# A change to a kernel

A Trainium2 kernel in raw Bass. Each change is traced through the code before it is run; then its result is given, and at the end why.

## The inputs

From the reference program:

~~~python
kernel_name = 'mk_gps_d1_gnn_r8_dc9ed9'
~~~

The reference program's inputs, by name, type and shape:

~~~text
x: float32 [6250, 256]
src: int32 [100000]
dst: int32 [100000]
L0_gnn_W: float32 [256, 256]
L0_gnn_b: float32 [256]
L0_mix_wq: float32 [256, 256]
L0_mix_bq: float32 [256]
L0_mix_wk: float32 [256, 256]
L0_mix_bk: float32 [256]
L0_mix_wv: float32 [256, 256]
L0_mix_bv: float32 [256]
L0_mix_wo: float32 [256, 256]
L0_mix_bo: float32 [256]
L0_ffn_gate_w: float32 [256, 8]
L0_ffn_gate_b: float32 [8]
L0_ffn_w1: float32 [8, 256, 1024]
L0_ffn_b1: float32 [8, 1024]
L0_ffn_w2: float32 [8, 1024, 256]
L0_ffn_b2: float32 [8, 256]
~~~

## The kernel

This version passes the check below. Parts that the changes do not touch are left out, as marked.

~~~python
from contextlib import ExitStack
import concourse.bass as bass
from concourse import mybir
F32 = mybir.dt.float32
F16 = mybir.dt.float16
I32 = mybir.dt.int32
ALU = mybir.AluOpType
ACT = mybir.ActivationFunctionType
AX = mybir.AxisListType.X
P = 128
D = 256
DK = D // P
HEADS = 8
HD = D // HEADS
HB = P // HD
N = 6250
NT = -(-N // P)
LAST = N - (NT - 1) * P
E = 100000
EC = -(-E // P)
G = 4
RQ = 4
RING = RQ * G
EB = -(-EC // RING)
EQ = EB * RQ
PACK = 256
ECP = EB * RING
EBLK = -(-ECP // P)
OQ = 4
EARLY = 3
NB = 4
NX = 8
F = 1024
FC = F // P
CAP = 977
SLOTS = 1024
JOBS = SLOTS // P
LO = 2048.0
ROW = D + 4
C_RSTD, C_NMR, C_PRB, C_TOK = D, D + 1, D + 2, D + 3
RB = 4
AFTER = 2
JB = 4
BIG = 1.0e6
EPS = 1e-5
PAD_DST = 100000.0
def gps_block(nc, x, src, dst, gnn_w, gnn_b, wq, bq, wk, bk, wv, bv, wo, bo,
              gate_w, gate_b, w1, b1, w2, b2, out):
    table = nc.dram_tensor("table", [NT * P, 2 * D], F16).ap()
    normed_t = nc.dram_tensor("normed_t", [NT, P, DK * P], F32).ap()
    rows = nc.dram_tensor("rows", [NX * SLOTS, ROW], F32).ap()
    rows_t = rows.rearrange("(s p) d -> s p d", p=P)
    x_t = x[0:(NT - 1) * P, :].rearrange("(t p) d -> t p d", p=P)
    out_t = out[0:(NT - 1) * P, :].rearrange("(t p) d -> t p d", p=P)
    with ExitStack() as ctx:
        def sb(name, shape, dt=F32):
            return ctx.enter_context(nc.sbuf_tensor(name, shape, dt))
        def bank(name):
            return ctx.enter_context(nc.psum_tensor(name, [P, 512], F32))
        def sem(name):
            return ctx.enter_context(nc.semaphore(name))
# ... lines 62 to 73 left out
        bos = sb("bos", [P, D])
# ... lines 75 to 85 left out
        eps = sb("eps", [P, 1])
# ... lines 87 to 99 left out
        words = spans[0:1, 0, :]
# ... lines 101 to 105 left out
        ring32 = gathered[:, :, :].rearrange("p a b -> p (a b)").bitcast(F32)
# ... lines 107 to 121 left out
        xtin = dif[:, 0:2, :]
        xres = dif[:, 2:4, :]
        qr, qe, qt, ahi = xn[:, 0, :], xn[:, 1, :], xn[:, 2, :], xn[:, 3, :]
        rden = sb("rden", [P, HEADS])
        o_sb, ot = kvw[:, 0, :], kvw[:, 1, :]
        deg = sb("deg", [P, 4])
        agg, agt = kvw[:, 2, :], kvw[:, 3, :]
        xb = kk[:, :]
        rows_sb = sb("rows_sb", [P, RB, ROW])
        row_at = sb("row_at", [P, RB], I32)
        x2 = wkv[:, 0, 0:D]
        x2t = wkv[:, 0, D:2 * D]
        lg = sb("lg", [P, 6, NX])
        sc = sb("sc", [P, 12])
        oh16 = sb("oh16", [P, NX], F16)
        cnt16 = sb("cnt16", [P, NX], F16)
        rn = sb("rn", [P, 2])
        tok = sb("tok", [P, 1])
        jrow = ring32[:, 0:JB * ROW].rearrange("p (a d) -> p a d", a=JB)
        y = ring32[:, JB * ROW:JB * ROW + 3 * D].rearrange("p (a d) -> p a d", a=3)
        empty = ring32[:, 0:ROW]
        xj, xjt = xn[:, 0, :], xn[:, 1, :]
        fin = wkv[:, 1, :].rearrange("p (a d) -> p a d", a=2)
        jtok = sb("jtok", [P, 2], I32)
        pA = bank("pA")
        pD = bank("pD")
        pT = bank("pT")
        pQ = bank("pQ")
        pH0 = bank("pH0")
        pH1 = bank("pH1")
        pY = bank("pY")
        pS = bank("pS")
        names = """w_edge w_qkv w_big consts iota_ok ident_ok
          e_src e_dst e_padded e_f32 e_ps e_copied e_bound e_bt e_lohi e_rowps e_row e_newps e_new e_baseps spans_ok idx_ok row_stored row_free fin_free
          x_in ln_stats ln_std ln_xn ln_hi ln_dif ln_lo xt_ps xt_sb kv_ps kb_ok v_ok ke_ok kk_ok
          kv_used kv_sum kvm_ok kvm_z rows_z rows_init
          slots relayed oh_slots oh_ready agg_done
          xt_in xr_in xb_ok q_ps qe_ok qt_ok att_ps o_ok ot_ps ot_sb dg_ok ahi_ok agg_ok agt_ps agt_sb x1_ps x1_ok
          st_ok ln2_ok sd_ok nm_ok x2_ok x2t_ps x2t_sb lg_ps nmx_ok ex_ok oh_ok pos_ps row_ok row_st scat_done
          tile_c y_used j_ready j_free xj_ok xjt_ps xjt_sb h0_ps h1_ps h0_sb h1_sb y_ps fin_ok fin_sc dve_c
          place_c agg_c att_c x1_c route_c route2_c
          sp_hold act_hold dve_hold pool_hold pe_hold""".split()
        S = {n: sem(n) for n in names}
        landed = [sem(f"landed{j}") for j in range(RQ)]
        j_in = [sem(f"j_in{b}") for b in range(JB)]
        xt_st = [sem(f"xt_st{b}") for b in range(NB)]
        tab_st = [sem(f"tab_st{b}") for b in range(NB)]
        block = ctx.enter_context(nc.Block())
        class Chain:
            def __init__(self, eng, s, at=0):
                self.eng, self.s, self.n, self.at = eng, s, 0, at
            def __call__(self, ins):
                ins.then_inc(self.s, 1)
                self.n += 1
                self.eng.wait_ge(self.s, self.at + self.n)
            def mark(self, ins):
                ins.then_inc(self.s, 1)
                self.n += 1
            def wait(self):
                self.eng.wait_ge(self.s, self.at + self.n)
        def hold(eng, name):
            eng.sem_inc(S[name], 1)
        def xin_f(a):
            g = ring32[:, 2 * NB * D:4 * NB * D]
            return g[:, a * EBLK * P:(a + 1) * EBLK * P].rearrange("p (b e) -> p b e", e=P)
        @block.sync
        def _(sp):
# ... lines 189 to 206 left out
            with nc.allow_non_contiguous_dma(reason="per-partition bias columns"):
                sp.dma_start(bqs[:, :], bq.rearrange("(k p) -> p k", p=P)).then_inc(S["w_qkv"], 16)
            def load(i, nb, rows_n):
                t0 = i * NB
                if nb == NB:
                    sp.dma_start(xin[:, i % 2, :, :], x_t[bass.ds(t0, NB), :, :].rearrange("t p d -> p t d")).then_inc(S["x_in"], 16)
                else:
                    sp.dma_start(xin[0:rows_n, i % 2, 0, :], x[(NT - 1) * P:N, :]).then_inc(S["x_in"], 16)
# ... lines 215 to 221 left out
            def store_t(i, j):
                t = i * NB + j
                sp.wait_ge(S["xt_sb"], t + 1)
                hold(sp, "sp_hold")
                sp.dma_start(normed_t[bass.ds(t, 1), :, :].rearrange("t p n -> p (t n)"), xt[:, j, :]).then_inc(xt_st[j], 16)
            def store_tab(i, j):
                t = i * NB + j
                sp.wait_ge(S["ln_lo"], t + 1)
                hold(sp, "sp_hold")
                sp.dma_start(tab_v[bass.ds(t, 1), :, :].rearrange("t p d -> p (t d)"), trow[:, j, :]).then_inc(tab_st[j], 16)
            def batch(i, nb, ahead):
                if ahead:
# ... lines 234 to 258 left out
            for t in range(2):
                sp.dma_start(xtin[:, t, :], normed_t[t, :, :]).then_inc(S["xt_in"], 16)
                sp.wait_ge(S["xt_in"], 16 * (t + 1))
            sp.dma_start(xres[:, 0, :], x_t[0, :, :]).then_inc(S["xr_in"], 16)
            sp.wait_ge(S["xr_in"], 16)
            def node_io(t, ahead):
                if ahead >= 1:
                    sp.wait_ge(S["q_ps"], t + 1)
                    hold(sp, "sp_hold")
                    sp.dma_start(xtin[:, t % 2, :], normed_t[bass.ds(t + 2, 1), :, :].rearrange("t p n -> p (t n)")).then_inc(S["xt_in"], 16)
                    hold(sp, "sp_hold")
                sp.wait_ge(S["xb_ok"], t + 1)
                hold(sp, "sp_hold")
                if ahead >= 1:
                    sp.dma_start(xres[:, (t + 1) % 2, :], x_t[bass.ds(t + 1, 1), :, :].rearrange("t p d -> p (t d)")).then_inc(S["xr_in"], 16)
                else:
                    sp.dma_start(xres[0:LAST, (t + 1) % 2, :], x[(NT - 1) * P:N, :]).then_inc(S["xr_in"], 16)
                sp.wait_ge(S["x1_ok"], t + 1)
                hold(sp, "sp_hold")
                sp.dma_start(out_t[bass.ds(t, 1), :, :].rearrange("t p d -> p (t d)"), rows_sb[:, t % RB, 0:D]).then_inc(S["row_st"], 16)
                sp.wait_ge(S["row_st"], t * 16 + 16)
                sp.sem_inc(S["row_stored"], 1)
                if ahead >= 1:
                    sp.wait_ge(S["xt_in"], t * 16 + 48)
                    hold(sp, "sp_hold")
                sp.wait_ge(S["xr_in"], t * 16 + 32)
                hold(sp, "sp_hold")
            with sp.Fori(0, NT - 2) as t:
                node_io(t, 2)
            node_io(NT - 2, 0)
            sp.wait_ge(S["x1_ok"], NT)
            sp.dma_start(out[(NT - 1) * P:N, :], rows_sb[0:LAST, (NT - 1) % RB, 0:D]).then_inc(S["row_st"], 16)
            sp.wait_ge(S["row_st"], 16 * NT)
            sp.wait_ge(S["scat_done"], 16 * (NT + 1))
            def load_rows(j, b):
                sp.dma_start(jrow[:, b, :], rows_t[bass.ds(j, 1), :, :].rearrange("t p d -> p (t d)")).then_inc(j_in[b], 16)
            def report(i, b):
                sp.wait_ge(j_in[b], i * 16 + 16)
                hold(sp, "sp_hold")
                sp.sem_inc(S["j_ready"], 1)
            for b in range(JB):
                load_rows(b, b)
            for b in range(JB - 1):
                report(0, b)
            with sp.Fori(0, NX * JOBS // JB - 1) as i:
                for b in range(JB):
                    sp.wait_ge(S["j_free"], i * JB + b + 1)
# ... lines 306 to 309 left out
                    else:
                        report(i + 1, b - 1)
            report(NX * JOBS // JB - 1, JB - 1)
            sp.wait_ge(S["fin_sc"], 16 * NX * JOBS)
        @block.gpsimd
        def _(g):
            edges = xin[:, :, :, :].rearrange("p a b c -> p (a b c)").bitcast(I32)
            g.memset(edges[:, 0:1024], int(PAD_DST)).then_inc(S["e_padded"], 1)
            g.memset(edges[:, 1024:2048], 0).then_inc(S["e_padded"], 1)
            g.iota(iota_i[:, :], [[1, P]], base=0, channel_multiplier=0).then_inc(S["iota_ok"], 1)
            g.iota(chunk_i[:, :], [[P, EBLK]], base=0, channel_multiplier=1).then_inc(S["iota_ok"], 1)
            g.memset(ident[:, :], 0.0).then_inc(S["consts"], 1)
            g.memset(tri[:, :], 1.0).then_inc(S["consts"], 1)
            g.memset(c16[:, 1:4, :], 1.0).then_inc(S["consts"], 1)
            g.memset(zero16, 0.0).then_inc(S["consts"], 1)
            g.memset(eps[:, :], EPS).then_inc(S["consts"], 1)
            g.memset(vv[:, :, :, :], 1.0).then_inc(S["consts"], 1)
            g.wait_ge(S["consts"], 6)
            g.affine_select(out=ident[:, :], in_=ident[:, :], compare_op=ALU.not_equal, fill=1.0, base=0,
                            pattern=[[-1, P]], channel_multiplier=1).then_inc(S["ident_ok"], 1)
            g.affine_select(out=tri[:, :], in_=tri[:, :], compare_op=ALU.is_ge, fill=0.0, base=0,
                            pattern=[[1, P]], channel_multiplier=-1).then_inc(S["ident_ok"], 1)
            def remainder(t, j):
                g.wait_ge(S["ln_hi"], t + 1)
                g.tensor_tensor(dif[:, j, :], xn[:, j, :], trow[:, j, 0:D], ALU.subtract).then_inc(S["ln_dif"], 1)
            with g.Fori(0, NT // NB) as i:
                for j in range(NB):
                    remainder(i * NB + j, j)
            remainder(NT - 1, 0)
            g.wait_ge(S["rows_z"], 1)
            g.dma_start(rows_t.rearrange("s p d -> p s d"), empty.rearrange("p (a d) -> p a d", a=1).broadcast_to([P, NX * JOBS, ROW])).then_inc(S["scat_done"], 16)
            g.wait_ge(S["scat_done"], 16)
            def scatter(t):
                g.wait_ge(S["scat_done"], t * 16 + 16)
                g.sem_inc(S["row_free"], 1)
                g.wait_ge(S["row_ok"], t + 1)
                hold(g, "pool_hold")
                def send(b):
                    g.indirect_dma_start(rows[:, :], bass.IndirectOffsetOnAxis(ap=row_at[:, b:b + 1], axis=0), rows_sb[:, b, :], None,
                                         bounds_check=NX * SLOTS - 1, oob_is_err=False).then_inc(S["scat_done"], 16)
                with g.If(t % RB < RB // 2):
                    with g.If(t % RB < 1):
                        send(0)
                    with g.Else():
                        send(1)
                    g.sem_inc(S["pool_hold"], 1)
                with g.Else():
                    with g.If(t % RB < RB - 1):
                        send(2)
                    with g.Else():
                        send(3)
                    g.sem_inc(S["pool_hold"], 1)
                g.sem_inc(S["pool_hold"], 1)
            for b in range(NB):
                g.wait_ge(tab_st[b], 16 * len(range(b, NT, NB)))
                g.wait_ge(xt_st[b], 16 * len(range(b, NT, NB)))
            g.wait_ge(S["spans_ok"], 1)
            ends = [g.value_load(rounds, min_val=EB, max_val=EB * NT)]
            def load_end(reg, t):
                g.load(reg, words[0:1, bass.ds(t, 1)])
                w = g.snap(reg)
                g.reg_mov(reg, w // PACK + w % PACK)
                g.reg_add(reg, reg, -1)
            def events(tile, tend, f):
                with g.While(lambda: g.snap(tend) < f - (RQ - 1)):
                    scatter(g.snap(tile))
                    g.reg_add(tile, tile, 1)
                    load_end(tend, g.snap(tile) + AFTER)
                g.sem_inc(S["pool_hold"], 1)
            def gather(i, s, tile=None, tend=None):
                first = isinstance(i, int) and i == 0
                f = i * RQ + s
                if s % 2 == 0:
                    g.tensor_copy(idx[:, s * G:(s + 2) * G], src_t[:, bass.ds((i % EB) * RING + s * G, 2 * G)]).then_inc(S["idx_ok"], 1)
                    g.wait_ge(S["idx_ok"], i * 2 + s // 2 + 1)
                    hold(g, "pool_hold")
                if not first:
                    events(tile, tend, f)
                g.wait_ge(S["slots"], f + 1)
                hold(g, "pool_hold")
                for j in range(s * G, (s + 1) * G):
                    g.indirect_dma_start(gathered[:, j, :], None, table[:, :],
                                         bass.IndirectOffsetOnAxis(ap=idx[:, j:j + 1], axis=0)).then_inc(landed[s], 16)
                if not (first and s == 0):
                    g.wait_ge(landed[(s - 1) % RQ], (i + 1) * 16 * G if s > 0 else i * 16 * G)
# ... lines 395 to 417 left out
        def _(a):
# ... lines 419 to 425 left out
            def std_(i, nb):
                a.wait_ge(S["ln_stats"], i + 1)
                a.activation(std[:, 0:nb], mv[:, 0:nb, 1], ACT.Sqrt, bias=eps[:, 0:1]).then_inc(S["ln_std"], 1)
            def high(i, j, fresh=False):
                a.wait_ge(S["ln_xn"], i * NB + j + 1)
                if not fresh:
                    a.sem_inc(S["act_hold"], 1)
                    a.wait_ge(tab_st[j], i * 16)
                a.activation(trow[:, j, 0:D], xn[:, j, :], ACT.Copy).then_inc(S["ln_hi"], 1)
            def low(i, j):
                a.wait_ge(S["ln_dif"], i * NB + j + 1)
                a.activation(trow[:, j, D:2 * D], dif[:, j, :], ACT.Copy, scale=LO).then_inc(S["ln_lo"], 1)
            def features(t, b):
                a.wait_ge(S["kv_used"], t + 1)
                a.sem_inc(S["act_hold"], 1)
                a.wait_ge(S["kb_ok"], t + 1)
                a.activation(vv[:, b, :, 0:P], pQY(b)[:, D:2 * D].rearrange("p (k n) -> p k n", k=DK), ACT.Copy).then_inc(S["v_ok"], 1)
                a.activation(kr[:, b, :], kb[:, b, :], ACT.Relu)
                a.activation(kb[:, b, :], kb[:, b, :], ACT.Exp).then_inc(S["ke_ok"], 1)
            def batch(i, nb):
                std_(i + 1, nb)
                for j in range(NB):
                    features(i * NB + j, j % 2)
                    if j == 0:
                        low(i, NB - 1)
                    elif j <= nb:
                        low(i + 1, j - 1)
                    if j < nb:
                        high(i + 1, j)
# ... lines 455 to 463 left out
            def query(t):
                a.wait_ge(S["q_ps"], t + 1)
                for out_, f in ((qr, ACT.Relu), (qe, ACT.Exp)):
                    for k in range(DK):
                        ins = a.activation(out_[:, k * P:(k + 1) * P], pQ[:, k * P:(k + 1) * P], f, bias=bqs[:, k:k + 1])
                ins.then_inc(S["qe_ok"], 1)
            def gate_in(t):
                a.wait_ge(S["x2t_ps"], t + 1)
                a.activation(x2t, pH0[:, 0:D], ACT.Copy).then_inc(S["x2t_sb"], 1)
            def softmax(t):
                a.wait_ge(S["nmx_ok"], t + 1)
                a.activation(lg[:, 1, :], lg[:, 0, :], ACT.Exp, bias=sc[:, 4:5], accum_out=sc[:, 5:6]).then_inc(S["ex_ok"], 1)
            def node(t, first=False, final=False):
                a.wait_ge(S["dg_ok"], t + 1)
                a.activation(ahi, pA[:, 0:D], ACT.Copy, scale=deg[:, 1:2]).then_inc(S["ahi_ok"], 1)
                a.wait_ge(S["ot_ps"], t + 1)
                a.activation(ot, pH1[:, 0:D], ACT.Copy).then_inc(S["ot_sb"], 1)
                if not first:
                    gate_in(t - 1)
                if not final:
                    query(t + 1)
                a.wait_ge(S["agt_ps"], t + 1)
                a.activation(agt, pT[:, 0:D], ACT.Copy).then_inc(S["agt_sb"], 1)
                if not first:
                    softmax(t - 1)
                a.wait_ge(S["st_ok"], t + 1)
                a.activation(sc[:, 2:3], sc[:, 1:2], ACT.Ln, bias=eps[:, 0:1]).then_inc(S["ln2_ok"], 1)
                a.wait_ge(S["ln2_ok"], t + 1)
                a.activation(sc[:, 2:3], sc[:, 2:3], ACT.Exp, scale=-0.5).then_inc(S["sd_ok"], 1)
                a.wait_ge(S["nm_ok"], t + 1)
                a.sem_inc(S["act_hold"], 1)
                a.activation(x2, rows_sb[:, t % RB, 0:D], ACT.Identity, scale=rn[:, 0:1], bias=rn[:, 1:2]).then_inc(S["x2_ok"], 1)
            query(0)
            node(0, first=True)
            with a.Fori(1, NT - 1) as t:
                node(t)
            node(NT - 1, final=True)
            gate_in(NT - 1)
            softmax(NT - 1)
            def columns(j):
                a.wait_ge(S["xjt_ps"], j + 1)
                a.activation(xjt, pT[:, 0:D], ACT.Copy).then_inc(S["xjt_sb"], 1)
            columns(0)
            def job(e, i, more=True):
                j = e * JOBS + i
                a.wait_ge(S["h0_ps"], j + 1)
                for c in range(FC // 2):
                    ins = a.activation(hs[:, c, :], pH0[:, c * P:(c + 1) * P], ACT.Relu, bias=b1s[:, bass.ds(e * FC + c, 1)])
                ins.then_inc(S["h0_sb"], 1)
                if more:
                    columns(j + 1)
# ... lines 515 to 521 left out
        def _(pe):
# ... lines 523 to 547 left out
            def turn(t, j):
                pe.wait_ge(S["ln_xn"], t + 1)
                pe.sem_inc(S["pe_hold"], 1)
                for k in range(DK):
                    ins = pe.transpose(pTS(j % 2)[:, k * P:(k + 1) * P], xn[:, j, k * P:(k + 1) * P], ident[:, :])
                ins.then_inc(S["xt_ps"], 1)
            def project(t, j):
                pe.wait_ge(S["xt_sb"], t + 1)
                for k in range(DK):
                    ins = pe.matmul(pQY(j % 2)[:, :], xt[:, j, k * P:(k + 1) * P], wkv[:, k, :], start=(k == 0), stop=(k == DK - 1))
                ins.then_inc(S["kv_ps"], 1)
            def sum_kv(t, b, rows_n=P, last=False):
                pe.wait_ge(S["kk_ok"], t + 1)
                pe.sem_inc(S["pe_hold"], 1)
                pe.wait_ge(S["v_ok"], t + 1)
                for k in range(DK):
                    ins = pe.matmul(kvp[k][:, 0:P + 1], kr[0:rows_n, b, k * P:(k + 1) * P], vv[0:rows_n, b, k, :], start=False, stop=last)
                ins.then_inc(S["kv_used"], 1)
            pe.sem_inc(S["kv_used"], 2)
            def batch(i, first=False):
                for j in range(NB):
                    t = i * NB + j
                    turn(t + 1, (j + 1) % NB)
                    project(t, j)
                    if not (first and j == 0):
                        sum_kv(t - 1, (j + 1) % 2)
# ... lines 574 to 579 left out
            sum_kv(NT - 1, 0, LAST, True)
            pe.wait_ge(S["kvm_ok"], 1)
            pe.sem_inc(S["slots"], RQ)
            pe.sem_inc(S["oh_slots"], OQ)
            with pe.register("held") as at_r, pe.register("pair") as pair_r:
                pe.reg_mov(at_r, 0)
                pe.reg_mov(pair_r, 1)
                def query(t):
                    pe.wait_ge(S["xt_in"], t * 16 + 16)
                    for m in range(DK):
                        for k in range(DK):
                            ins = pe.matmul(pQ[:, m * P:(m + 1) * P], wqs[:, k, m * P:(m + 1) * P], xtin[:, t % 2, k * P:(k + 1) * P],
                                            start=(k == 0), stop=(k == DK - 1))
                    ins.then_inc(S["q_ps"], 1)
                def read_out(t):
                    pe.wait_ge(S["qt_ok"], t + 1)
                    for k in range(DK):
                        ins = pe.matmul(pQ[:, k * (P + HB):(k + 1) * (P + HB)], qt[:, k * P:(k + 1) * P], kvm[:, k, :], start=True, stop=True)
                    ins.then_inc(S["att_ps"], 1)
                def load_span(t):
                    return pe.value_load(words[0:1, bass.ds(t, 1)], min_val=1, max_val=EQ * NT * PACK)
                def sum_rows(t, w):
                    lo = pe.snap(w // PACK)
                    last = pe.snap(lo + w % PACK - 1)
                    at = pe.snap(at_r)
                    with pe.If(at < lo):
                        with pe.Fori(at, lo) as f:
                            pe.wait_ge(S["relayed"], f + 1)
                            pe.sem_inc(S["slots"], 1)
                        pe.sem_inc(S["pe_hold"], 1)
                    pe.matmul(pA[:, :], zero16, any16, start=True, stop=False)
                    pe.matmul(pD[:, 0:1], zero16, any16[:, 0:1], start=True, stop=False)
                    def add(f, final):
                        n = pe.snap(pair_r)
                        pe.wait_ge(S["relayed"], f + 1)
                        pe.sem_inc(S["pe_hold"], 1)
                        pe.wait_ge(S["oh_ready"], n)
                        for j in range(G):
                            stop = final and j == G - 1
                            m = pe.matmul(pA[:, :], onehot[:, n % OQ, j, :], gathered[:, (f % RQ) * G + j, :], start=False, stop=stop)
                            if j == G - 1 and not final:
                                m.then_inc(S["slots"], 1)
                            m = pe.matmul(pD[:, 0:1], onehot[:, n % OQ, j, :], ones16[:, 0:1], start=False, stop=stop)
                        m.then_inc(S["oh_slots"], 1)
                        pe.reg_add(pair_r, pair_r, 1)
                    with pe.If(lo < last):
                        with pe.Fori(lo, last) as f:
# ... lines 627 to 631 left out
                def gate_in(t):
                    pe.wait_ge(S["x2_ok"], t + 1)
                    for k in range(DK):
                        ins = pe.transpose(pH0[:, k * P:(k + 1) * P], x2[:, k * P:(k + 1) * P], ident[:, :])
                    ins.then_inc(S["x2t_ps"], 1)
                def gate(t):
                    pe.wait_ge(S["x2t_sb"], t + 1)
                    for k in range(DK):
                        ins = pe.matmul(pS[:, 0:NX], x2t[:, k * P:(k + 1) * P], gws[:, k, :], start=(k == 0), stop=(k == DK - 1))
                    ins.then_inc(S["lg_ps"], 1)
                def count(t):
                    pe.wait_ge(S["oh_ok"], t + 1)
                    pe.matmul(pS[:, NX:2 * NX], tri16, oh16[:, :], start=True, stop=False)
                    pe.matmul(pS[:, NX:2 * NX], ones16, cnt16[:, :], start=False, stop=True).then_inc(S["pos_ps"], 1)
                def node(t, first=False, final=False):
                    pe.wait_ge(S["o_ok"], t + 1)
                    for k in range(DK):
                        ins = pe.transpose(pH1[:, k * P:(k + 1) * P], o_sb[:, k * P:(k + 1) * P], ident[:, :])
                    ins.then_inc(S["ot_ps"], 1)
                    if not first:
                        gate_in(t - 1)
                    if not final:
                        query(t + 1)
                    pe.wait_ge(S["agg_ok"], t + 1)
                    for k in range(DK):
                        ins = pe.transpose(pT[:, k * P:(k + 1) * P], agg[:, k * P:(k + 1) * P], ident[:, :])
                    ins.then_inc(S["agt_ps"], 1)
                    if not first:
                        gate(t - 1)
                    pe.wait_ge(S["ot_sb"], t + 1)
                    for k in range(DK):
                        pe.matmul(pY[:, 0:D], ot[:, k * P:(k + 1) * P], wos[:, k, :], start=(k == 0), stop=False)
                    pe.wait_ge(S["agt_sb"], t + 1)
                    for k in range(DK):
                        ins = pe.matmul(pY[:, 0:D], agt[:, k * P:(k + 1) * P], wgs[:, k, :], start=False, stop=(k == DK - 1))
                    ins.then_inc(S["x1_ps"], 1)
                    if not final:
                        w = load_span(t + 1)
                        read_out(t + 1)
                    if not first:
                        count(t - 1)
                    if not final:
                        sum_rows(t + 1, w)
# ... lines 675 to 682 left out
                gate_in(NT - 1)
                pe.wait_ge(S["row_ok"], NT - 1)
                pe.sem_inc(S["pe_hold"], 1)
                gate(NT - 1)
                count(NT - 1)
            pe.wait_ge(S["w_big"], 16 * 18)
            def columns(j):
                pe.wait_ge(S["xj_ok"], j + 1)
                for k in range(DK):
                    ins = pe.transpose(pT[:, k * P:(k + 1) * P], xj[:, k * P:(k + 1) * P], ident[:, :])
                ins.then_inc(S["xjt_ps"], 1)
# ... lines 694 to 718 left out
        def _(v):
# ... lines 720 to 747 left out
            def wide(ap):
                return ap.rearrange("p (a b) -> p a b", a=1).broadcast_to([P, NT, EBLK])
# ... lines 750 to 802 left out
            def norm(i, j):
                v.tensor_scalar(xn[:, j, :], xin[:, i % 2, j, :], mv[:, j, 0:1], rstd[:, j:j + 1], ALU.subtract, ALU.mult).then_inc(S["ln_xn"], 1)
            def columns_out(t, j):
                v.wait_ge(S["xt_ps"], t + 1)
                v.tensor_copy(xt[:, j, :], pTS(j % 2)[:, 0:D]).then_inc(S["xt_sb"], 1)
            def keys(t, b):
                v.wait_ge(S["kv_ps"], t + 1)
                v.tensor_tensor(kb[:, b, :], pQY(b)[:, 0:D], bks[:, :], ALU.add).then_inc(S["kb_ok"], 1)
            def features(t, b):
                v.wait_ge(S["ke_ok"], t + 1)
                v.scalar_tensor_tensor(kr[:, b, :], kb[:, b, :], 1.0, kr[:, b, :], ALU.min, ALU.add).then_inc(S["kk_ok"], 1)
# ... lines 814 to 819 left out
                        v.sem_inc(S["dve_hold"], 1)
# ... lines 821 to 823 left out
                        v.sem_inc(S["dve_hold"], 1)
                    if j == NB - 1:
                        v.wait_ge(xt_st[0], i * 16 + 16)
                        v.sem_inc(S["dve_hold"], 1)
# ... lines 828 to 843 left out
            c = Chain(v, S["dve_c"], c1)
            v.wait_ge(S["kv_used"], NT + 2)
            for k in range(DK):
                ps = (pH0, pH1)[k]
                for h in range(HB):
                    r = slice(h * HD, (h + 1) * HD)
                    c.mark(v.tensor_copy(kvm[r, k, P + h:P + h + 1], ps[r, P:P + 1]))
            c.wait()
            for k in range(DK):
                ps = (pH0, pH1)[k]
                for h in range(HB):
                    r = slice(h * HD, (h + 1) * HD)
                    c.mark(v.scalar_tensor_tensor(kvm[r, k, h * HD:(h + 1) * HD], bvs[r, k * P + h * HD:k * P + (h + 1) * HD],
                                                  kvm[r, k, P + h:P + h + 1], ps[r, h * HD:(h + 1) * HD], ALU.mult, ALU.add))
            c.mark(v.memset(empty[:, 0:C_TOK], 0.0))
            c.mark(v.memset(empty[:, C_TOK:ROW].bitcast(I32), N))
            c.mark(v.tensor_copy(tile_iota[:, :], iota_row[:, :]))
            c(v.tensor_copy(tok[:, :], chunk_id[:, 0:1]))
            v.sem_inc(S["rows_z"], 1)
            v.sem_inc(S["kvm_ok"], 1)
            v.sem_inc(S["xb_ok"], 1)
            v.sem_inc(S["row_stored"], RB)
            v.sem_inc(S["row_free"], RB - 1)
            v.sem_inc(S["fin_free"], 2)
            c2 = c1 + c.n
            K = {"place_c": 1, "agg_c": 5, "att_c": 2, "x1_c": 7, "route_c": 4, "route2_c": 9, "tile_c": 1}
            def part(name, t):
                return Chain(v, S[name], t * K[name])
            with v.register("pair_v") as pair_r, v.register("word_v") as word_r:
                v.reg_mov(pair_r, 1)
                def one_hots(lo, hi):
                    with v.Fori(lo, hi) as ch:
                        n = v.snap(pair_r)
                        v.wait_ge(S["oh_slots"], n)
                        v.tensor_tensor(onehot[:, n % OQ, :, :],
                                        tile_iota[:, :].rearrange("p (a n) -> p a n", a=1).broadcast_to([P, G, P]),
                                        dst_t[:, bass.ds(ch % EQ * G, G)].rearrange("p (g a) -> p g a", a=1).broadcast_to([P, G, P]),
                                        ALU.is_equal).then_inc(S["oh_ready"], 1)
                        v.reg_add(pair_r, pair_r, 1)
                def span():
                    w = v.snap(word_r)
                    return v.snap(w // PACK), v.snap(w % PACK)
                def early():
                    lo, n = span()
                    with v.If(n < EARLY):
                        one_hots(lo, lo + n)
                    with v.Else():
                        one_hots(lo, lo + EARLY)
                    v.sem_inc(S["dve_hold"], 1)
                def late():
                    lo, n = span()
                    with v.If(n > EARLY):
                        one_hots(lo + EARLY, lo + n)
                        v.sem_inc(S["dve_hold"], 1)
                def queries(t):
                    v.wait_ge(S["qe_ok"], t + 1)
                    v.scalar_tensor_tensor(qt, qe, 1.0, qr, ALU.min, ALU.add).then_inc(S["qt_ok"], 1)
                def attend(t):
                    k = part("att_c", t)
                    v.wait_ge(S["att_ps"], t + 1)
                    att = pQ[:, 0:DK * (P + HB)].rearrange("p (k n) -> p k n", k=DK)
                    k(v.tensor_scalar(rden[:, :].rearrange("p (k h) -> p k h", k=DK), att[:, :, P:P + HB], 1e-6, None, ALU.add))
                    k(v.reciprocal(rden[:, :], rden[:, :]))
                    for m in range(DK):
                        ins = v.tensor_tensor(o_sb[:, m * P:(m + 1) * P].rearrange("p (h d) -> p h d", d=HD),
                                              att[:, m, 0:P].rearrange("p (h d) -> p h d", d=HD),
                                              rden[:, m * HB:(m + 1) * HB].rearrange("p (h a) -> p h a", a=1).broadcast_to([P, HB, HD]), ALU.mult)
                    ins.then_inc(S["o_ok"], 1)
                    assert k.n == K["att_c"]
                def mean(t, final):
                    k = part("agg_c", t)
                    v.wait_ge(S["agg_done"], t + 1)
                    k.mark(v.tensor_scalar(deg[:, 2:3], pD[:, 0:1], 1.0, None, ALU.min))
                    k(v.tensor_scalar(deg[:, 0:1], pD[:, 0:1], 1.0, None, ALU.max))
                    v.reciprocal(deg[:, 1:2], deg[:, 0:1]).then_inc(S["dg_ok"], 1)
                    v.wait_ge(S["dg_ok"], t + 1)
                    k.mark(v.tensor_scalar(deg[:, 3:4], deg[:, 1:2], 1.0 / LO, None, ALU.mult))
                    v.wait_ge(S["xr_in"], t * 16 + 16)
                    k(v.tensor_tensor(xb, xres[:, t % 2, :], bos[:, :], ALU.add))
                    if not final:
                        v.load(word_r, words[0:1, bass.ds(t + 1, 1)])
                    v.wait_ge(S["ahi_ok"], t + 1)
                    v.scalar_tensor_tensor(agg, pA[:, D:2 * D], deg[:, 3:4], ahi, ALU.mult, ALU.add).then_inc(S["agg_ok"], 1)
                    k(v.scalar_tensor_tensor(xb, bgs[:, :], deg[:, 2:3], xb, ALU.mult, ALU.add))
                    v.sem_inc(S["xb_ok"], 1)
                    assert k.n == K["agg_c"]
                def residual(t):
                    k = part("x1_c", t)
                    v.wait_ge(S["row_stored"], t + 1)
                    v.sem_inc(S["dve_hold"], 1)
                    v.wait_ge(S["row_free"], t + 1)
                    v.sem_inc(S["dve_hold"], 1)
                    v.wait_ge(S["x1_ps"], t + 1)
                    v.tensor_tensor(rows_sb[:, t % RB, 0:D], pY[:, 0:D], xb, ALU.add).then_inc(S["x1_ok"], 1)
                    v.wait_ge(S["x1_ok"], t + 1)
                    hold(v, "dve_hold")
                    k(v.bn_stats(stats[:, 0, :], rows_sb[:, t % RB, 0:D]))
                    hold(v, "dve_hold")
                    v.bn_aggr(sc[:, 0:2], stats[:, 0, :]).then_inc(S["st_ok"], 1)
                    v.wait_ge(S["sd_ok"], t + 1)
                    k(v.tensor_tensor(sc[:, 10:11], sc[:, 2:3], sc[:, 2:3], ALU.mult))
                    k(v.scalar_tensor_tensor(sc[:, 10:11], sc[:, 1:2], EPS, sc[:, 10:11], ALU.add, ALU.mult))
                    k(v.tensor_scalar(sc[:, 10:11], sc[:, 10:11], -0.5, 1.5, ALU.mult, ALU.add))
                    k(v.tensor_tensor(rn[:, 0:1], sc[:, 10:11], sc[:, 2:3], ALU.mult))
                    k(v.scalar_tensor_tensor(rn[:, 1:2], sc[:, 0:1], -1.0, rn[:, 0:1], ALU.mult, ALU.mult))
                    k(v.tensor_copy(rows_sb[:, t % RB, C_RSTD:C_NMR + 1], rn[:, :]))
                    v.sem_inc(S["nm_ok"], 1)
                    assert k.n == K["x1_c"]
                def route(t):
                    k = part("route_c", t)
                    v.wait_ge(S["lg_ps"], t + 1)
                    k(v.tensor_tensor(lg[:, 0, :], pS[:, 0:NX], gbs[:, :], ALU.add))
                    k(v.tensor_reduce(sc[:, 3:4], lg[:, 0, :], AX, ALU.max))
                    v.tensor_scalar(sc[:, 4:5], sc[:, 3:4], -1.0, None, ALU.mult).then_inc(S["nmx_ok"], 1)
                    k(v.scalar_tensor_tensor(lg[:, 2, :], lg[:, 0, :], sc[:, 3:4], expert_m8[:, :], ALU.is_ge, ALU.mult))
                    k(v.tensor_reduce(sc[:, 6:7], lg[:, 2, :], AX, ALU.min))
                    v.tensor_scalar(oh16[:, :], expert_m8[:, :], sc[:, 6:7], None, ALU.is_equal).then_inc(S["oh_ok"], 1)
                    assert k.n == K["route_c"]
                def place(t):
                    k = part("route2_c", t)
                    v.wait_ge(S["ex_ok"], t + 1)
                    k.mark(v.reciprocal(rows_sb[:, t % RB, C_PRB:C_PRB + 1], sc[:, 5:6]))
                    v.wait_ge(S["pos_ps"], t + 1)
                    k(v.tensor_tensor(lg[:, 3, :], pS[:, NX:2 * NX], oh16[:, :], ALU.mult))
                    k.mark(v.tensor_reduce(sc[:, 7:8], lg[:, 3, :], AX, ALU.add))
                    k.mark(v.tensor_tensor(cnt16[:, :], cnt16[:, :], oh16[:, :], ALU.add))
                    k(v.tensor_scalar(sc[:, 8:9], sc[:, 6:7], float(SLOTS), float(NX * SLOTS - 1), ALU.mult, ALU.add))
                    k.mark(v.tensor_copy(rows_sb[:, t % RB, C_TOK:C_TOK + 1].bitcast(I32), tok[:, :]))
                    k.mark(v.tensor_scalar(sc[:, 9:10], sc[:, 7:8], float(CAP), BIG, ALU.is_gt, ALU.mult))
                    k(v.tensor_tensor(sc[:, 8:9], sc[:, 8:9], sc[:, 7:8], ALU.add))
                    k(v.tensor_tensor(row_at[:, bass.ds(t % RB, 1)], sc[:, 8:9], sc[:, 9:10], ALU.add))
                    assert k.n == K["route2_c"], k.n
                    v.sem_inc(S["row_ok"], 1)
                    p = part("place_c", t)
                    p(v.tensor_scalar(tok[:, :], tok[:, :], float(P), None, ALU.add))
                def node(t, first=False, final=False):
                    late()
                    mean(t, final)
                    if not final:
                        p = part("tile_c", t)
                        p(v.tensor_scalar(tile_iota[:, :], tile_iota[:, :], float(P), None, ALU.add))
                        queries(t + 1)
                    if not first:
                        route(t - 1)
                    if not final:
                        early()
                    residual(t)
                    if not final:
                        attend(t + 1)
                    if not first:
                        place(t - 1)
                v.load(word_r, words[0:1, 0:1])
                early()
                queries(0)
                attend(0)
                node(0, first=True)
                with v.Fori(1, NT - 1) as t:
                    node(t)
                node(NT - 1, final=True)
                route(NT - 1)
                place(NT - 1)
            K3 = 7
            def columns(j):
                v.wait_ge(S["j_ready"], j + 1)
                v.sem_inc(S["dve_hold"], 1)
                v.tensor_scalar(xj, jrow[:, j % JB, 0:D], jrow[:, j % JB, C_RSTD:C_RSTD + 1], jrow[:, j % JB, C_NMR:C_NMR + 1],
                                ALU.mult, ALU.add).then_inc(S["xj_ok"], 1)
            def job(e, i, more=True):
                j = e * JOBS + i
                k = Chain(v, S["dve_c"], c2 + j * K3)
                v.wait_ge(S["h1_ps"], j + 1)
                for q in range(FC // 2, FC):
                    ins = v.tensor_scalar(hs[:, q, :], pH1[:, (q - FC // 2) * P:(q - FC // 2 + 1) * P],
                                          b1s[:, bass.ds(e * FC + q, 1)], 0.0, ALU.add, ALU.max)
                ins.then_inc(S["h1_sb"], 1)
                if more:
                    v.wait_ge(S["xjt_ps"], j + 2)
                    v.sem_inc(S["dve_hold"], 1)
                    columns(j + 2)
                v.wait_ge(S["y_ps"], j + 1)
                v.tensor_tensor(y[:, 0, :], pY[:, 0:D], b2s[:, bass.ds(e, 1), :].rearrange("p a d -> p (a d)"), ALU.add).then_inc(S["y_used"], 1)
                v.wait_ge(S["y_used"], j + 2)
                hold(v, "dve_hold")
# ... lines 1027 to 1029 left out
                v.sem_inc(S["dve_hold"], 1)
# ... lines 1031 to 1051 left out
_INS = ["x", "src", "dst", "L0_gnn_W", "L0_gnn_b", "L0_mix_wq", "L0_mix_bq", "L0_mix_wk", "L0_mix_bk", "L0_mix_wv", "L0_mix_bv",
        "L0_mix_wo", "L0_mix_bo", "L0_ffn_gate_w", "L0_ffn_gate_b", "L0_ffn_w1", "L0_ffn_b1", "L0_ffn_w2", "L0_ffn_b2"]
_OUTS = [((N, D), "float32")]
def kernel(**inputs):
# ... lines 1056 to 1061 left out
    for name in _INS:
        a = _np.ascontiguousarray(inputs[name])
        arrays[f"in_{name}_dram"] = a
        args.append(nc.dram_tensor(f"in_{name}_dram", a.shape, _mybir.dt.from_np(a.dtype), kind="ExternalInput").ap())
    for i, (shape, dtype) in enumerate(_OUTS):
        dt = _mybir.dt.from_np(_np.dtype(dtype))
        args.append(nc.dram_tensor(f"out_{i}_dram", shape, dt, kind="ExternalOutput").ap())
# ... lines 1069 to 1073 left out
~~~

## The check

Each version is built for the chip and then run in the instruction-level simulator with its race detector on. The run must end, and the outputs must be finite and agree with the reference within bounds. A version can fail by a data race, a semaphore race, a deadlock, NaN or inf, wrong values, a read of memory that it has not written, or a refusal by the build. The simulator fills memory that was never written with NaN and refuses most reads of bytes that still belong to an earlier tile.

## Change 1, to the kernel above

~~~diff
--- before.py
+++ after.py
@@ -26,7 +26,7 @@
 PACK = 256
 ECP = EB * RING
 EBLK = -(-ECP // P)
-OQ = 4
+OQ = 6
 EARLY = 3
 NB = 4
 NX = 8
@@ -139,7 +139,7 @@
         tok = sb("tok", [P, 1])
         jrow = ring32[:, 0:JB * ROW].rearrange("p (a d) -> p a d", a=JB)
         y = ring32[:, JB * ROW:JB * ROW + 3 * D].rearrange("p (a d) -> p a d", a=3)
-        empty = ring32[:, 0:ROW]
+        empty = rows_sb[:, 0, :]
         xj, xjt = xn[:, 0, :], xn[:, 1, :]
         fin = wkv[:, 1, :].rearrange("p (a d) -> p a d", a=2)
         jtok = sb("jtok", [P, 2], I32)
@@ -154,12 +154,12 @@
         names = """w_edge w_qkv w_big consts iota_ok ident_ok
           e_src e_dst e_padded e_f32 e_ps e_copied e_bound e_bt e_lohi e_rowps e_row e_newps e_new e_baseps spans_ok idx_ok row_stored row_free fin_free
           x_in ln_stats ln_std ln_xn ln_hi ln_dif ln_lo xt_ps xt_sb kv_ps kb_ok v_ok ke_ok kk_ok
-          kv_used kv_sum kvm_ok kvm_z rows_z rows_init
+          kv_used kv_sum kvm_ok kvm_z rows_z
           slots relayed oh_slots oh_ready agg_done
           xt_in xr_in xb_ok q_ps qe_ok qt_ok att_ps o_ok ot_ps ot_sb dg_ok ahi_ok agg_ok agt_ps agt_sb x1_ps x1_ok
-          st_ok ln2_ok sd_ok nm_ok x2_ok x2t_ps x2t_sb lg_ps nmx_ok ex_ok oh_ok pos_ps row_ok row_st scat_done
+          st_ok sd_ok nm_ok x2_ok x2t_ps x2t_sb lg_ps nmx_ok ex_ok oh_ok pos_ps row_ok row_st scat_done
           tile_c y_used j_ready j_free xj_ok xjt_ps xjt_sb h0_ps h1_ps h0_sb h1_sb y_ps fin_ok fin_sc dve_c
-          place_c agg_c att_c x1_c route_c route2_c
+          place_c agg_c att_c x1_c norm_c route_c route2_c
           sp_hold act_hold dve_hold pool_hold pe_hold""".split()
         S = {n: sem(n) for n in names}
         landed = [sem(f"landed{j}") for j in range(RQ)]
@@ -322,6 +322,8 @@
             g.memset(tri[:, :], 1.0).then_inc(S["consts"], 1)
             g.memset(c16[:, 1:4, :], 1.0).then_inc(S["consts"], 1)
             g.memset(zero16, 0.0).then_inc(S["consts"], 1)
+            g.memset(empty[:, 0:C_TOK], 0.0).then_inc(S["rows_z"], 1)
+            g.memset(empty[:, C_TOK:ROW].bitcast(I32), N).then_inc(S["rows_z"], 1)
             g.memset(eps[:, :], EPS).then_inc(S["consts"], 1)
             g.memset(vv[:, :, :, :], 1.0).then_inc(S["consts"], 1)
             g.wait_ge(S["consts"], 6)
@@ -329,6 +331,8 @@
                             pattern=[[-1, P]], channel_multiplier=1).then_inc(S["ident_ok"], 1)
             g.affine_select(out=tri[:, :], in_=tri[:, :], compare_op=ALU.is_ge, fill=0.0, base=0,
                             pattern=[[1, P]], channel_multiplier=-1).then_inc(S["ident_ok"], 1)
+            g.wait_ge(S["rows_z"], 2)
+            g.dma_start(rows_t.rearrange("s p d -> p s d"), empty.rearrange("p (a d) -> p a d", a=1).broadcast_to([P, NX * JOBS, ROW])).then_inc(S["scat_done"], 16)
             def remainder(t, j):
                 g.wait_ge(S["ln_hi"], t + 1)
                 g.tensor_tensor(dif[:, j, :], xn[:, j, :], trow[:, j, 0:D], ALU.subtract).then_inc(S["ln_dif"], 1)
@@ -336,9 +340,6 @@
                 for j in range(NB):
                     remainder(i * NB + j, j)
             remainder(NT - 1, 0)
-            g.wait_ge(S["rows_z"], 1)
-            g.dma_start(rows_t.rearrange("s p d -> p s d"), empty.rearrange("p (a d) -> p a d", a=1).broadcast_to([P, NX * JOBS, ROW])).then_inc(S["scat_done"], 16)
-            g.wait_ge(S["scat_done"], 16)
             def scatter(t):
                 g.wait_ge(S["scat_done"], t * 16 + 16)
                 g.sem_inc(S["row_free"], 1)
@@ -363,6 +364,7 @@
             for b in range(NB):
                 g.wait_ge(tab_st[b], 16 * len(range(b, NT, NB)))
                 g.wait_ge(xt_st[b], 16 * len(range(b, NT, NB)))
+            g.wait_ge(S["scat_done"], 16)
             g.wait_ge(S["spans_ok"], 1)
             ends = [g.value_load(rounds, min_val=EB, max_val=EB * NT)]
             def load_end(reg, t):
@@ -487,9 +489,7 @@
                 if not first:
                     softmax(t - 1)
                 a.wait_ge(S["st_ok"], t + 1)
-                a.activation(sc[:, 2:3], sc[:, 1:2], ACT.Ln, bias=eps[:, 0:1]).then_inc(S["ln2_ok"], 1)
-                a.wait_ge(S["ln2_ok"], t + 1)
-                a.activation(sc[:, 2:3], sc[:, 2:3], ACT.Exp, scale=-0.5).then_inc(S["sd_ok"], 1)
+                a.activation(sc[:, 2:3], sc[:, 1:2], ACT.Sqrt, bias=eps[:, 0:1]).then_inc(S["sd_ok"], 1)
                 a.wait_ge(S["nm_ok"], t + 1)
                 a.sem_inc(S["act_hold"], 1)
                 a.activation(x2, rows_sb[:, t % RB, 0:D], ACT.Identity, scale=rn[:, 0:1], bias=rn[:, 1:2]).then_inc(S["x2_ok"], 1)
@@ -613,7 +613,7 @@
                         n = pe.snap(pair_r)
                         pe.wait_ge(S["relayed"], f + 1)
                         pe.sem_inc(S["pe_hold"], 1)
-                        pe.wait_ge(S["oh_ready"], n)
+                        pe.wait_ge(S["oh_ready"], n + 1)
                         for j in range(G):
                             stop = final and j == G - 1
                             m = pe.matmul(pA[:, :], onehot[:, n % OQ, j, :], gathered[:, (f % RQ) * G + j, :], start=False, stop=stop)
@@ -855,18 +855,15 @@
                     r = slice(h * HD, (h + 1) * HD)
                     c.mark(v.scalar_tensor_tensor(kvm[r, k, h * HD:(h + 1) * HD], bvs[r, k * P + h * HD:k * P + (h + 1) * HD],
                                                   kvm[r, k, P + h:P + h + 1], ps[r, h * HD:(h + 1) * HD], ALU.mult, ALU.add))
-            c.mark(v.memset(empty[:, 0:C_TOK], 0.0))
-            c.mark(v.memset(empty[:, C_TOK:ROW].bitcast(I32), N))
             c.mark(v.tensor_copy(tile_iota[:, :], iota_row[:, :]))
             c(v.tensor_copy(tok[:, :], chunk_id[:, 0:1]))
-            v.sem_inc(S["rows_z"], 1)
             v.sem_inc(S["kvm_ok"], 1)
             v.sem_inc(S["xb_ok"], 1)
             v.sem_inc(S["row_stored"], RB)
             v.sem_inc(S["row_free"], RB - 1)
             v.sem_inc(S["fin_free"], 2)
             c2 = c1 + c.n
-            K = {"place_c": 1, "agg_c": 5, "att_c": 2, "x1_c": 7, "route_c": 4, "route2_c": 9, "tile_c": 1}
+            K = {"place_c": 1, "agg_c": 5, "att_c": 2, "x1_c": 1, "norm_c": 3, "route_c": 4, "route2_c": 9, "tile_c": 1}
             def part(name, t):
                 return Chain(v, S[name], t * K[name])
             with v.register("pair_v") as pair_r, v.register("word_v") as word_r:
@@ -910,18 +907,16 @@
                                               rden[:, m * HB:(m + 1) * HB].rearrange("p (h a) -> p h a", a=1).broadcast_to([P, HB, HD]), ALU.mult)
                     ins.then_inc(S["o_ok"], 1)
                     assert k.n == K["att_c"]
-                def mean(t, final):
+                def mean(t):
                     k = part("agg_c", t)
+                    v.wait_ge(S["xr_in"], t * 16 + 16)
+                    k(v.tensor_tensor(xb, xres[:, t % 2, :], bos[:, :], ALU.add))
                     v.wait_ge(S["agg_done"], t + 1)
                     k.mark(v.tensor_scalar(deg[:, 2:3], pD[:, 0:1], 1.0, None, ALU.min))
                     k(v.tensor_scalar(deg[:, 0:1], pD[:, 0:1], 1.0, None, ALU.max))
                     v.reciprocal(deg[:, 1:2], deg[:, 0:1]).then_inc(S["dg_ok"], 1)
                     v.wait_ge(S["dg_ok"], t + 1)
-                    k.mark(v.tensor_scalar(deg[:, 3:4], deg[:, 1:2], 1.0 / LO, None, ALU.mult))
-                    v.wait_ge(S["xr_in"], t * 16 + 16)
-                    k(v.tensor_tensor(xb, xres[:, t % 2, :], bos[:, :], ALU.add))
-                    if not final:
-                        v.load(word_r, words[0:1, bass.ds(t + 1, 1)])
+                    k(v.tensor_scalar(deg[:, 3:4], deg[:, 1:2], 1.0 / LO, None, ALU.mult))
                     v.wait_ge(S["ahi_ok"], t + 1)
                     v.scalar_tensor_tensor(agg, pA[:, D:2 * D], deg[:, 3:4], ahi, ALU.mult, ALU.add).then_inc(S["agg_ok"], 1)
                     k(v.scalar_tensor_tensor(xb, bgs[:, :], deg[:, 2:3], xb, ALU.mult, ALU.add))
@@ -940,15 +935,15 @@
                     k(v.bn_stats(stats[:, 0, :], rows_sb[:, t % RB, 0:D]))
                     hold(v, "dve_hold")
                     v.bn_aggr(sc[:, 0:2], stats[:, 0, :]).then_inc(S["st_ok"], 1)
+                    assert k.n == K["x1_c"]
+                def scale(t):
+                    k = part("norm_c", t)
                     v.wait_ge(S["sd_ok"], t + 1)
-                    k(v.tensor_tensor(sc[:, 10:11], sc[:, 2:3], sc[:, 2:3], ALU.mult))
-                    k(v.scalar_tensor_tensor(sc[:, 10:11], sc[:, 1:2], EPS, sc[:, 10:11], ALU.add, ALU.mult))
-                    k(v.tensor_scalar(sc[:, 10:11], sc[:, 10:11], -0.5, 1.5, ALU.mult, ALU.add))
-                    k(v.tensor_tensor(rn[:, 0:1], sc[:, 10:11], sc[:, 2:3], ALU.mult))
+                    k(v.reciprocal(rn[:, 0:1], sc[:, 2:3]))
                     k(v.scalar_tensor_tensor(rn[:, 1:2], sc[:, 0:1], -1.0, rn[:, 0:1], ALU.mult, ALU.mult))
                     k(v.tensor_copy(rows_sb[:, t % RB, C_RSTD:C_NMR + 1], rn[:, :]))
                     v.sem_inc(S["nm_ok"], 1)
-                    assert k.n == K["x1_c"]
+                    assert k.n == K["norm_c"]
                 def route(t):
                     k = part("route_c", t)
                     v.wait_ge(S["lg_ps"], t + 1)
@@ -978,20 +973,25 @@
                     p(v.tensor_scalar(tok[:, :], tok[:, :], float(P), None, ALU.add))
                 def node(t, first=False, final=False):
                     late()
-                    mean(t, final)
                     if not final:
+                        v.load(word_r, words[0:1, bass.ds(t + 1, 1)])
+                        v.wait_ge(S["oh_ready"], v.snap(pair_r))
+                        v.sem_inc(S["dve_hold"], 1)
                         p = part("tile_c", t)
                         p(v.tensor_scalar(tile_iota[:, :], tile_iota[:, :], float(P), None, ALU.add))
+                        early()
+                    mean(t)
+                    if not final:
                         queries(t + 1)
                     if not first:
                         route(t - 1)
-                    if not final:
-                        early()
                     residual(t)
                     if not final:
                         attend(t + 1)
+                    scale(t)
                     if not first:
                         place(t - 1)
+                v.sem_inc(S["oh_ready"], 1)
                 v.load(word_r, words[0:1, 0:1])
                 early()
                 queries(0)
~~~

### Trace

1. The diff in order.
 - `OQ` 4 to 6: `onehot` slots, `n % OQ`, `oh_slots`.
 - `empty` moves from `ring32` to `rows_sb[:, 0, :]`.
 - Names: `rows_init`, `ln2_ok` go; `norm_c` comes.
 - Pool: two memsets of `empty` (`rows_z`), the fill DMA of `rows` moved early, its `scat_done` wait moved before `spans_ok`.
 - ScalarE: Ln+Exp become one Sqrt raising `sd_ok`.
 - PE: `oh_ready` threshold n becomes n + 1.
 - VectorE: the `empty` memsets and `rows_z` increment go; `K` changes.
 - `mean`: `xb` add first, `word_r` load out.
 - `residual` splits off `scale`, placed after `attend(t + 1)`.
 - `node`: load, `oh_ready` wait, `tile_iota` step and `early()` precede `mean(t)`.
 - One starting increment of `oh_ready`.

2. `OQ = 6`. `pe.sem_inc(S["oh_slots"], OQ)` gives 6; the writer of pair n waits `oh_slots >= n`, the first pair being 1. Pairs 1 to 6 pass and fill slots 1,2,3,4,5,0. Pair 7 uses slot 1 and needs 7, so pair 1 consumed, by the increment on its last pD matmul. Matmuls complete in program order, so both readers of slot 1 are finished. A middle pair 100 needs 94 consumed and reuses pair 94's slot. The allocation line of `onehot` is left out. If each slot holds G*P fp16 values, growth is 2*512*2 = 2 KiB per partition; no total can be formed.

3. Does `oh_ready` still match? `v.sem_inc(S["oh_ready"], 1)` makes it 1, and after n one-hots it is n + 1, PE's new threshold. On VectorE, `pair_r` is 1 + produced, and `v.wait_ge(S["oh_ready"], v.snap(pair_r))` asks for 1 + produced: every one-hot complete. With 3 produced: value 4, wait 4. All increments come from VectorE and the bare one precedes the first one-hot, so no other source can meet a threshold early.

4. Can `tile_iota` be overwritten under a read? Formerly `agg_done` covered this. Now the step 3 wait covers all reads by one-hots, and `p(...)` on `tile_c` completes the add before `early()` reads it. Tile t gets its late one-hots with t*128, and tile t+1's early ones with (t+1)*128. The count for `tile_c` stays 1 per node.

5. `word_r`: the initial load gives tile 0 for `early()`; `node(0)` runs `late()` with it, then loads word 1 for its `early()`. `node(1)`'s `late()` uses word 1. The last load is in `node(NT - 2)`, word NT-1, used by the final `late()`. The order is right.

6. Can `early()` before `mean(t)` deadlock? Let C be the pair total through tile t. Pair C+3 needs consumed >= C-3, so PE must progress in `sum_rows(t)`. That call follows `read_out(t)` and `count(t-2)`, fed by `queries(t)` and `route(t-2)`, both in VectorE's `node(t-1)`, complete by then. PE also needs `relayed`, hence Pool gathers through end(t). Pool calls `scatter(tile)` when end(tile+2) < f-3; with f <= end(t) that gives tile <= t-3, whose `place` ran in `node(t-2)`. For t = 0 and 1 no scatter is needed for these rounds. The cycle does not exist. Part of `sum_rows` is left out.

7. `empty`. Who writes it before the DMA? Pool's two memsets cover columns 0:259 and 259:260 of slot 0, and `g.wait_ge(S["rows_z"], 2)` precedes the DMA. Completion semaphores cover the cross-core concern. The operands are SBUF fp32 and int32, legal on Pool, and the 2-D view accepts the same rearrange.

8. Could `residual(0)` overwrite slot 0 while the DMA reads it? `row_stored` and `row_free` start at RB and RB-1 from VectorE, so neither orders it. The other path: `residual(0)` waits `x1_ps`, PE waits `agg_ok(0)`, VectorE waits `agg_done(0)`, and PE's `add` waits `relayed`, which needs gathered rounds. Pool issues its gathers only after the added `g.wait_ge(S["scat_done"], 16)`. The full 16 means the data landed, as the Trainium skill says under DMA. The span has at least one round (`min_val=1`), so tile 0 cannot skip it. This closes the access, taking `relayed` as following the landings; its increments are left out.

9. `scatter(0)` waits 16, then raises the semaphore to 32; the final SP wait 16*(NT+1) still counts one fill plus NT scatters. The ordering of fill before scatter on DRAM `rows` holds by the wait at 16. No printed early code touches `rows_sb`.

10. `mean` count: `xb` add 1, min 2, max 3, `deg` 3 gives 4, final `xb` 5; `K` is 5. The early `xb` write: its last reader is `residual(t-1)`, completed through `x1_ok`. `xres[:, t % 2]` is covered by `xr_in >= 16t+16`. SP loads tile t after `xb_ok >= t`, which is 1 + completed means, so `mean(t-1)` gives t+1 and suffices; it does not need `agg_done(t)`. `xb` is `kk`; at t = 0 the write now precedes `agg_done(0)`. Its printed users are only this stage.

11. `residual` now counts one Chain step, `bn_stats`; `scale` counts reciprocal, `rn[:, 1:2]` and copy: 3. Both agree with `K`. Removing two memset marks lowers `c.n`, and `c2 = c1 + c.n` follows.

12. Norm values: Sqrt(var + eps) and its reciprocal give rstd, then -mean*rstd, the right formula. `sc[:, 1:2]` is written by `bn_aggr`, ordered by `st_ok`. `eps` was written on Pool long before. Mean `sc[:, 0:1]` is visible since `sd_ok` follows `st_ok`. The Trainium skill warns that sqrt has a loose ULP budget though a measured maximum of 58; this is small beside any plausible bound, with a slight chance of a flipped expert.

13. `scale(t)` behind `attend(t + 1)`: it waits `att_ps(t+1)`, from `read_out(t+1)`, from `queries(t+1)`, from ScalarE's `query(t+1)`, issued before its `st_ok` and `nm_ok` waits. PE reaches `read_out(t+1)` after `x1_ps(t)`. `gate_in(t)` comes later in PE's `node(t+1)`. No circle forms, and for NT-1 `attend` is skipped.

14. PSUM pS: `place(t-1)` reads it after `scale(t)`, while `gate(t)` writes it. PE's `gate(t)` sits behind `agg_ok(t+1)`, raised after `place(t-1)`; at the end, `row_ok >= NT-1` guards it. `rn` is overwritten only after `sd_ok(t)`, which follows `x2(t-1)` on ScalarE, strict FIFO. pQ for `query(t+2)` waits on `o_ok(t+1)`.

15. No fault emerges. The riskiest new access is the fill DMA's read of `rows_sb[:, 0, :]` against `residual(0)`, closed by `g.wait_ge(S["scat_done"], 16)` ahead of the gathers. Remaining doubt lies in the unprinted `onehot` allocation and early users of `rows_sb` or `kk`. The forecast is a pass.

Verdict before the run: it passes the check (chance of passing: 82 in 100).

### Result

The version passed the check.

## Why change 1 passed

A near version failed with a data race:

~~~text
RaceCondition: Single-core race (core 0)
READ(deg) without proper synchronization with prior op WRITE(deg) which is DVE instruction #411, but this READ is only synchronized with DVE instructions through #410.
Prior Instruction I-3255 : DVE TensorScalarPtr wait:S[dg_ok]>=1 out=[dt.float32@deg_set+3:[[4, 128], [1, 1]]] in=[dt.float32@deg_set+1:[[4, 128], [1, 1]], 0.00048828125] op0=AluOpType.mult reverse0=False op1=AluOpType.bypass reverse1=False apply_transpose=False is_tensor_scalar_addr=False is_scalar_tensor_tensor=False is_tensor_tensor_scan=False negate_second_output=False  update:S[agg_c]++1
[cut]
~~~

From that version to this one:

~~~diff
--- before.py
+++ after.py
@@ -917,5 +917,5 @@
                     v.reciprocal(deg[:, 1:2], deg[:, 0:1]).then_inc(S["dg_ok"], 1)
                     v.wait_ge(S["dg_ok"], t + 1)
-                    k.mark(v.tensor_scalar(deg[:, 3:4], deg[:, 1:2], 1.0 / LO, None, ALU.mult))
+                    k(v.tensor_scalar(deg[:, 3:4], deg[:, 1:2], 1.0 / LO, None, ALU.mult))
                     v.wait_ge(S["ahi_ok"], t + 1)
                     v.scalar_tensor_tensor(agg, pA[:, D:2 * D], deg[:, 3:4], ahi, ALU.mult, ALU.add).then_inc(S["agg_ok"], 1)
~~~

The easiest place to break is `mean`. The `agg` instruction takes `deg[:, 3:4]` as a per-partition scalar, and `deg[:, 3:4]` is written just before it on the same engine. The original wrote it with `k.mark`, but the line after the `xr_in` wait, `k(v.tensor_tensor(xb, ...))`, waited for all `agg_c` increments: min 1, max 2, `deg[:, 3:4]` 3, `xb` 4. Moving that add to the front takes the wait away. The counts become `xb` 1, min 2, max 3, `deg[:, 3:4]` 4, and this version waits for 4 because it writes `k(v.tensor_scalar(deg[:, 3:4], ...))`.

The near version kept `k.mark`. The waits left were `dg_ok`, raised by the reciprocal, and `ahi_ok`, whose ScalarE producer itself waits only on `dg_ok`. Neither covers the later write. The message says so: the write is DVE #411, output `deg_set+3`, update `S[agg_c]++1`, and the read is synchronized only through #410. The reader is likely the `agg` instruction; the message is cut before naming it. #410 is likely the reciprocal.

The deciding rule is from the message and the Trainium skill's VectorE page: program order does not make a same-engine read-after-write safe, and a just-written `[P,1]` scalar can be read stale. The near version's result on a chip was not run.

The trace in hindsight. The forecast was right. Step 10 counted `deg[:, 3:4]` as 4 and the final `xb` as 5, which is correct, but checked only the total against `K`. It never said that the changed `k(...)` is what waits before the `agg` read, so the most fragile dependency stayed unargued.
Step 8 gives too little support for "The span has at least one round (`min_val=1`)": that bound is on the packed word, and 256 satisfies it with `w % PACK` equal to 0. It shows at least one round only where `w // PACK` is 0, which the step does not establish for tile 0; the claim itself may well hold. Steps 6 and 8 also rested on left-out lines of `sum_rows` and the `relayed` increments. The pass settles, for the simulator, the doubts over the `onehot` space and early users of `rows_sb` and `kk`.

To carry over. When an instruction is moved away from a run of `mark` calls, check whether its wait was the one covering an earlier marked write, and whether the next reader on the same engine still has a wait that reaches that write's count. A matching total of increments does not show this.
